# A change to a kernel

A Trainium2 kernel in Tile for eight cores. Each change is traced through the code before it is run; then its result is given, and at the end why.

## The inputs

From the reference program:

~~~python
kernel_name = 'mk_decoder_preln_d1_seqx_r4_f9f6ab'
~~~

The reference program's inputs, by name, type and shape, before any split over the cores:

~~~text
x: bfloat16 [8, 256, 256]
ctx_1024: bfloat16 [8, 256, 256]
L0_attn_Wq: bfloat16 [256, 256]
L0_attn_bq: bfloat16 [256]
L0_attn_Wk: bfloat16 [256, 256]
L0_attn_bk: bfloat16 [256]
L0_attn_Wv: bfloat16 [256, 256]
L0_attn_bv: bfloat16 [256]
L0_attn_Wo: bfloat16 [256, 256]
L0_attn_bo: bfloat16 [256]
L0_xattn_Wq: bfloat16 [256, 256]
L0_xattn_Wk: bfloat16 [256, 256]
L0_xattn_Wv: bfloat16 [256, 256]
L0_xattn_Wfc: bfloat16 [256, 256]
L0_ffn_gamma: bfloat16 [256]
L0_ffn_beta: bfloat16 [256]
L0_ffn_Wg: bfloat16 [8, 256]
L0_ffn_W1: bfloat16 [8, 256, 1024]
L0_ffn_b1: bfloat16 [8, 1024]
L0_ffn_W2: bfloat16 [8, 1024, 256]
L0_ffn_b2: bfloat16 [8, 256]
~~~

## The kernel

This version passes the check below.

~~~python
import numpy as np
import ml_dtypes
from concourse import bass, mybir
from concourse.libnrt import TRN2_NUM_CORES_PER_NODE as NODE
from concourse.libnrt import PhysicalAddress, get_dma_mask_from_physical, logical_to_physical_core_id
from concourse.kernels.custom_comms.operand import DstId, remote_transfer
F32 = mybir.dt.float32
BF = mybir.dt.bfloat16
I32 = mybir.dt.int32
U32 = mybir.dt.uint32
AF = mybir.ActivationFunctionType
OP = mybir.AluOpType
AX = mybir.AxisListType
ET = mybir.EngineType
P = 128
EPS = 1e-5
W = 256
def input_shard_spec():
    ax = ("core_a", "core_b", "hbm")
    return {"x": (ax, None, None), "ctx_1024": (ax, None, None)}
def kernel(tc, ins, outs):
    nc = tc.nc
    with (
        tc.sbuf_pool(name="sb", bufs=1) as sb,
        tc.sbuf_pool(name="rot", bufs=4) as rot,
        tc.psum_pool(name="ps", bufs=6) as ps,
    ):
        body(tc, nc, ins, outs[0], sb, rot, ps)
def body(tc, nc, ins, out, sb, rot, ps):
    V, S, G, T, SY = nc.vector, nc.scalar, nc.gpsimd, nc.tensor, nc.sync
    g = lambda n: ins["L0_" + n]
    cb_ = np.zeros((P, 392), np.float32)
    cb_[:, 0:128] = np.eye(128)
    cb_[:, 128:256] = np.kron(np.eye(8), np.ones((16, 16)))
    cb_[:, 256:264] = np.kron(np.eye(8), np.ones((16, 1)))
    cb_[:, 264:392] = np.triu(np.ones((128, 128)), 1)
    cdram = nc.inline_tensor(cb_.astype(ml_dtypes.bfloat16), name="consts_bf")
    iodram = nc.inline_tensor(np.tile(np.arange(1, W + 1), (P, 1)).astype(ml_dtypes.bfloat16), name="consts_io")
    def bank(dt=F32, shape=None):
        return ps.tile(shape or [P, 512], dt, name="bank", tag="bank")
    def ld(eng, name, shape, src, dt=BF):
        t = sb.tile(shape, dt, name=name)
        eng.dma_start(out=t[:], in_=src)
        return t
    nat = lambda ap: ap.rearrange("(t p) d -> p t d", p=P)
    row = lambda ap: ap.rearrange("(o d) -> o d", o=1)
    S.preload_act_table_set("natural_log_exp_and_others")
    pid = nc.partition_id()
    with tc.manual_schedule():
        def ldT(name, src):
            t = sb.tile([P, 2, 256], BF, name=name)
            SY.dma_start_transpose(out=t[:], in_=src)
            return t
        xs = ld(SY, "xs", [P, 2, 256], nat(ins["x"][0, :, :]))
        cst = ld(S, "cst", [P, 392], cdram[:, :])
        ident, ltri = cst[:, 0:128], cst[:, 264:392]
        wk_n = ld(SY, "wk_n", [P, 2, 256], nat(g("attn_Wk")[:, :]))
        wv_n = ld(SY, "wv_n", [P, 2, 256], nat(g("attn_Wv")[:, :]))
        wq_n = ld(SY, "wq_n", [P, 2, 256], nat(g("attn_Wq")[:, :]))
        cx = ld(SY, "cx", [P, 2, 256], nat(ins["ctx_1024"][0, :, :]))
        wkv = sb.tile([P, 2, 2, 256], BF, name="wkv")
        SY.dma_start(out=wkv[:, :, 0, :], in_=nat(g("xattn_Wk")[:, :]))
        SY.dma_start(out=wkv[:, :, 1, :], in_=nat(g("xattn_Wv")[:, :]))
        wo_n = ld(SY, "wo_n", [P, 2, 256], nat(g("attn_Wo")[:, :]))
        woT = ldT("woT", g("attn_Wo")[:, :])
        qm = sb.tile([P, 2, 256], BF, name="qm")
        SY.dma_start(out=qm[:], in_=nat(g("xattn_Wq")[:, :]))
        wfc = sb.tile([P, 2, 272], BF, name="wfc")
        SY.dma_start(out=wfc[:, :, 0:256], in_=nat(g("xattn_Wfc")[:, :]))
        ones = sb.tile([P, 512], BF, name="ones")
        V.memset(ones[:], 1.0)
        brow = sb.tile([P, 4, 256], BF, name="brow")
        V.memset(brow[:], 0.0)
        vin = sb.tile([P, 256], BF, name="vin")
        V.memset(vin[:], 0.0)
        b2n = sb.tile([P, 256], BF, name="b2n")
        V.memset(b2n[:], 0.0)
        b1t = sb.tile([P, 8, P], BF, name="b1t")
        V.memset(b1t[:], 0.0)
        def brow_ld(i, n):
            G.dma_start(out=brow[0:1, i, :], in_=row(g(n)[:]))
        brow_ld(0, "attn_bk")
        brow_ld(2, "attn_bv")
        brow_ld(1, "attn_bq")
        w1 = [sb.tile([P, 2, 1024], BF, name=f"w1_{e}") for e in range(8)]
        w2 = [sb.tile([P, 8, 256], BF, name=f"w2_{e}") for e in range(8)]
        def w2_ld(e, fs):
            SY.dma_start(out=w2[e][:, fs, :], in_=g("ffn_W2")[e, :, :].rearrange("(k p) d -> p k d", p=P)[:, fs, :])
        for e in range(8):
            SY.dma_start(out=w1[e][:], in_=g("ffn_W1")[e, :, :].rearrange("(k p) f -> p k f", p=P))
            if e == 0:
                wfT = ldT("wfT", g("xattn_Wfc")[:, :])
                iota = ld(SY, "iota", [P, W], iodram[:, :])
            else:
                w2_ld(e - 1, slice(0, 8))
        w2_ld(7, slice(0, 4))
        w2_ld(7, slice(4, 8))
        onef = sb.tile([P, P], F32, name="onef")
        V.memset(onef[:], 1.0)
        ye = [sb.tile([P, 2, W], BF, name=f"ye{i}") for i in range(2)]
        yT = sb.tile([P, 2, 512 + W], BF, name="yT")
        hh = [sb.tile([P, 8, W], BF, name=f"hh{i}") for i in range(2)]
        every = sb.tile([P, 8, 512], BF, name="every")
        fsel = sb.tile([P, 8, W], BF, name="fsel")
        def warm(n):
            pw = bank()
            for _ in range(n):
                T.matmul(pw[:], ones[:, 0:P], ones[:], start=True, stop=True)
        def T2(name, w=256, dt=BF):
            return sb.tile([P, 2, w], dt, name=name)
        mhalf = sb.tile([P, 2], F32, name="mhalf")
        G.memset(mhalf[:], -0.5)
        def cb(name, val):
            t = sb.tile([P, 1], F32, name=name)
            V.memset(t[:], float(val))
            return t[:]
        LN16 = float(0.5 * np.log(65536.0))
        c_eps, c_eps10, c_den = cb("c_eps", EPS), cb("c_eps10", 1e-10 / 1.00001), cb("c_den", 1e-6)
        def rsq(dst, src, bias, tag):
            l = rot.tile(list(src.shape), F32, name="l", tag="rsq" + tag)
            S.activation(l[:], src, AF.Ln, bias=bias)
            S.activation(dst, l[:], AF.Exp, scale=-0.5)
        def transp(src):
            pt = bank(BF, [P, 2, 256])
            for t in range(2):
                for k in range(2):
                    T.transpose(pt[:, k, t * P:(t + 1) * P], src[:, t, k * P:(k + 1) * P], ident)
            return pt
        warm(6)
        mv = sb.tile([P, 2, 2], F32, name="mv")
        rstd = sb.tile([P, 2], F32, name="rstd")
        h, xc = T2("h"), T2("xc")
        hT = sb.tile([P, 2, 2, P], BF, name="hT")
        wkT = T2("wkT")
        sts = []
        for t in range(2):
            st = rot.tile([P, 6], F32, name="st")
            V.bn_stats(st[:], xs[:, t, :])
            sts.append(st)
        for t in range(2):
            V.bn_aggr(mv[:, t, :], sts[t][:])
        rsq(rstd[:], mv[:, :, 1], c_eps, "a")
        brow_ld(3, "attn_bo")
        G.dma_start(out=vin[0:8, :], in_=g("ffn_Wg")[:, :])
        G.dma_start(out=vin[8:9, :], in_=row(g("ffn_gamma")[:]))
        G.dma_start(out=vin[9:10, :], in_=row(g("ffn_beta")[:]))
        G.dma_start(out=b2n[0:8, :], in_=g("ffn_b2")[:, :])
        G.dma_start(out=b1t[0:8, :, :], in_=g("ffn_b1")[:, :].rearrange("e (k f) -> k e f", f=P))
        for t in range(2):
            V.tensor_scalar(xc[:, t, :], xs[:, t, :], mv[:, t, 0:1], None, OP.subtract)
        wqT, wvT, cT = T2("wqT"), T2("wvT"), T2("cT")
        pt = transp(wk_n)
        S.copy(wkT[:], pt[:])
        ptv = transp(wv_n)
        for t in range(2):
            V.tensor_scalar(h[:, t, :], xc[:, t, :], rstd[:, t:t + 1], None, OP.mult)
        for t in range(2):
            ph_ = bank(BF, [P, 2, P])
            for k in range(2):
                T.transpose(ph_[:, k, :], h[:, t, k * P:(k + 1) * P], ident)
            (V.tensor_copy if t == 0 else S.copy)(hT[:, t, :, :], ph_[:])
        S.copy(wvT[:], ptv[:])
        pt = transp(wq_n)
        V.tensor_copy(wqT[:], pt[:])
        small = ps.tile([P, 256], F32, name="small", tag="small", bufs=1)
        o1 = ones[:, 0:P]
        kr, ke, vs, qr, qe = T2("kr"), T2("ke"), T2("vs"), T2("qr"), T2("qe")
        m_ = sb.tile([P, 256], F32, name="phi_m")
        r_ = sb.tile([P, 256], F32, name="phi_r")
        rq = T2("phi_q", dt=F32)
        pk = []
        for t in range(2):
            pk.append(bank())
            for k in range(2):
                T.matmul(pk[t][:, 0:256], hT[:, t, k, :], wkT[:, k, :], start=(k == 0), stop=False)
            T.matmul(pk[t][:, 0:256], o1, brow[:, 0, :], start=False, stop=True)
        ptc = transp(cx)
        pv = [bank(F32, [P, 256]) for _ in range(2)]
        for t in range(2):
            for k in range(2):
                T.matmul(pv[t][:], hT[:, t, k, :], wvT[:, k, :], start=(k == 0), stop=False)
            T.matmul(pv[t][:], o1, brow[:, 2, :], start=False, stop=True)
        for k in range(2):
            for c in range(2):
                T.matmul(small[:, k:k + 1], wo_n[:, c, k * P:(k + 1) * P], ones[:, 0:1], start=(c == 0), stop=(c == 1))
        pq = [bank(F32, [P, 256]) for _ in range(2)]
        for m in range(2):
            for k in range(2):
                T.matmul(pq[m][:], wqT[:, k, m * P:(m + 1) * P], hT[:, :, k, :], start=(k == 0), stop=False)
            T.matmul(pq[m][:], brow[:, 1, m * P:(m + 1) * P], ones[:, 0:256], start=False, stop=True)
        wom = sb.tile([P, 2], F32, name="wom")
        boc, bocc = sb.tile([P, 2], F32, name="boc"), sb.tile([P, 2], F32, name="bocc")
        cols = sb.tile([P, 2, 10], F32, name="cols")
        V.tensor_scalar(m_[:], pk[0][:, 0:256], 0.0, None, OP.min)
        S.activation(r_[:], pk[1][:, 0:256], AF.Relu, scale=-1.0)
        V.tensor_scalar(kr[:, 0, :], pk[0][:, 0:256], 0.0, None, OP.max)
        S.activation(ke[:, 0, :], m_[:], AF.Exp)
        S.activation(ke[:, 1, :], r_[:], AF.Exp, scale=-1.0)
        V.tensor_scalar(kr[:, 1, :], pk[1][:, 0:256], 0.0, None, OP.max)
        V.tensor_copy(vs[:, 0, :], pv[0][:])
        S.copy(vs[:, 1, :], pv[1][:])
        V.tensor_copy(cT[:], ptc[:])
        for m in range(2):
            S.activation(rq[:, m, :], pq[m][:], AF.Relu, scale=-1.0)
        for m in range(2):
            S.activation(qe[:, m, :], rq[:, m, :], AF.Exp, scale=-1.0)
        V.tensor_scalar(wom[:], small[:, 0:2], 1.0 / 256, None, OP.mult)
        V.tensor_scalar(qr[:, 0, :], pq[0][:], 0.0, None, OP.max)
        S.activation(qr[:, 1, :], pq[1][:], AF.Relu)
        bob = sb.tile([P, 2], BF, name="bob")
        wocT = T2("wocT")
        G.tensor_scalar(wocT[:, 0, :], woT[:, 0, :], wom[:, 0:1], None, OP.subtract)
        kvm, kz = T2("kvm", P), T2("kz", P)
        pz = ps.tile([P, 2, P], F32, name="pz", tag="acc", bufs=1)
        kparts = [(x, t) for t in range(2) for x in (kr, ke)]
        for m in range(2):
            for i, (x, t) in enumerate(kparts):
                T.matmul(small[:, 44 + m:45 + m], x[:, t, m * P:(m + 1) * P], ones[:, 0:1], start=(i == 0), stop=(i == 3))
        zs = sb.tile([P, 2], F32, name="zs")
        V.tensor_copy(zs[:], small[:, 44:46])
        mask = cst[:, 128:256]
        for m in range(2):
            V.tensor_scalar(kz[:, m, :], mask, zs[:, m:m + 1], None, OP.mult)
        for m in range(2):
            mm = slice(m * P, (m + 1) * P)
            for i, (x, t) in enumerate(kparts):
                T.matmul(pz[:, m, :], x[:, t, mm], vs[:, t, mm], start=(i == 0), stop=(i == 3))
        for k in range(2):
            T.matmul(small[:, 16 + k * 10:26 + k * 10], vin[:, k * P:(k + 1) * P], ident[:, 0:10], start=True, stop=True)
            T.matmul(small[:, 36 + k:37 + k], brow[:, 3, k * P:(k + 1) * P], ident[:, 0:1], start=True, stop=True)
        V.tensor_copy(cols[:], small[:, 16:36].rearrange("p (k e) -> p k e", k=2))
        V.tensor_copy(boc[:], small[:, 36:38])
        V.tensor_copy(bob[:], boc[:])
        pd = bank(F32, [P, 2, 256])
        for m in range(2):
            for x in (qe, qr):
                T.matmul(pd[:, m, :], kz[:, m, :], x[:, m, :], start=(x is qe), stop=(x is qr))
        den, rd = T2("den", dt=F32), T2("rd", dt=F32)
        for m in range(2):
            S.activation(den[:, m, :], pd[:, m, :], AF.Ln, bias=c_den)
        for m in range(2):
            S.activation(rd[:, m, :], den[:, m, :], AF.Exp, scale=-1.0)
        for m in range(2):
            V.tensor_tensor(kvm[:, m, :], pz[:, m, :], mask, OP.mult)
        gam = sb.tile([P, 2], F32, name="gam")
        gb = sb.tile([P, 2, 17], F32, name="gb")
        G.memset(gb[:, :, 8:9], -1.0 / 4096)
        G.tensor_scalar(gam[:], cols[:, :, 8], float(1.00001 ** -0.5), None, OP.mult)
        bet = cols[:, :, 9]
        for k in range(2):
            G.tensor_scalar(gb[:, k, 0:8], cols[:, k, 0:8], gam[:, k:k + 1], None, OP.mult)
            G.tensor_scalar(gb[:, k, 9:17], cols[:, k, 0:8], cols[:, k, 9:10], None, OP.mult)
        pc = [bank(), None]
        def ctx_kv(t):
            for k in range(2):
                T.matmul(pc[t][:], cT[:, k, t * P:(t + 1) * P], wkv[:, k, :, :].rearrange("p a b -> p (a b)"), start=(k == 0), stop=(k == 1))
        ctx_kv(0)
        pn = bank(F32, [P, 2, 256])
        for m in range(2):
            for x in (qe, qr):
                T.matmul(pn[:, m, :], kvm[:, m, :], x[:, m, :], start=(x is qe), stop=(x is qr))
        for k in range(2):
            T.matmul(small[:, 40:41], o1, bob[:, k:k + 1], start=(k == 0), stop=(k == 1))
        pc[1] = bank()
        ctx_kv(1)
        nk = sb.tile([P, 2], F32, name="nk")
        nkm = sb.tile([P, 2], F32, name="nkm")
        rk = sb.tile([P, 2], BF, name="rk")
        vvs = [rot.tile([P, 256], F32, name="vv") for _ in range(2)]
        V.tensor_copy(vvs[0][:], pc[0][:, 256:512])
        for t in range(2):
            junk = rot.tile([P, 256], F32, name="junk")
            S.activation(junk[:], pc[t][:, 0:256], AF.Square, accum_out=nk[:, t:t + 1])
        S.copy(vvs[1][:], pc[1][:, 256:512])
        oT, prod = T2("oT"), T2("prod")
        gT = sb.tile([P, 2, 2, 17], BF, name="gT")
        V.tensor_scalar(wocT[:, 1, :], woT[:, 1, :], wom[:, 1:2], None, OP.subtract)
        V.scalar_tensor_tensor(bocc[:], small[:, 40:41].to_broadcast([P, 2]), -1.0 / 256, boc[:], OP.mult, OP.add)
        V.tensor_copy(gT[:, 0, :, :], gb[:])
        V.tensor_tensor(gT[:, 1, :, :], gb[:], gT[:, 0, :, :], OP.subtract)
        for m in range(2):
            V.tensor_tensor(oT[:, m, :], pn[:, m, :], rd[:, m, :], OP.mult)
        xT, xsq = T2("x1cT"), T2("xsq")
        pxs = []
        for c in range(2):
            px = bank()
            for t in range(2):
                T.matmul(px[:, t * P:(t + 1) * P], xc[:, t, c * P:(c + 1) * P], ident, start=(t == 0), stop=False, skip_group_check=True)
            pxs.append(px)
        pa = ps.tile([P, 2, 256], F32, name="pa", tag="acc", bufs=1)
        def y1_part(t):
            T.matmul(pa[:, t, :], ident, xs[:, t, :], start=(t == 0), stop=False, skip_group_check=True)
            T.matmul(pa[:, t, :], ident, cx[:, t, :], start=False, stop=False, skip_group_check=True)
            T.matmul(pa[:, t, :], o1, brow[:, 3, :], start=False, stop=False, skip_group_check=True)
        def y1_attn(t):
            for m in range(2):
                T.matmul(pa[:, t, :], oT[:, m, t * P:(t + 1) * P], woT[:, m, :], start=False, stop=(m == 1), skip_group_check=True)
        for m in range(2):
            for c in range(2):
                T.matmul(pxs[c][:, 0:256], wocT[:, m, c * P:(c + 1) * P], oT[:, m, :], start=False, stop=(m == 1), skip_group_check=True)
        y1_part(0)
        gsb = sb.tile([P, 8], F32, name="gsb")
        cbias = sb.tile([P, 8], F32, name="cbias")
        for j in range(2):
            for k in range(2):
                T.matmul(small[:, 48:65], o1, gT[:, j, k, :], start=(j + k == 0), stop=(j + k == 2))
        for m in range(2):
            for j in range(2):
                for k in range(2):
                    T.matmul(small[:, 66 + m * 9:75 + m * 9], wfT[:, k, m * P:(m + 1) * P], gT[:, j, k, 0:9], start=(j + k == 0), stop=(j + k == 2))
        for k in range(2):
            T.matmul(small[:, 208 + k * 8:216 + k * 8], b2n[:, k * P:(k + 1) * P], ident[:, 0:8], start=True, stop=True)
        for y in ye:
            G.memset(y[:], 0.0)
        G.tensor_scalar(nkm[:], nk[:], 1e-24, None, OP.max)
        G.tensor_tensor(rk[:], nkm[:], mhalf[:], OP.pow)
        V.tensor_scalar(xT[:, 0, :], pxs[0][:, 0:256], bocc[:, 0:1], None, OP.add)
        S.activation(xT[:, 1, :], pxs[1][:, 0:256], AF.Identity, bias=bocc[:, 1:2])
        V.tensor_tensor(prod[:, 0, :], pc[0][:, 0:256], vvs[0][:], OP.mult)
        V.tensor_tensor(prod[:, 1, :], pc[1][:, 0:256], vvs[1][:], OP.mult)
        V.tensor_copy(wfc[:, :, 256:265], small[:, 66:84].rearrange("p (m e) -> p m e", m=2))
        V.tensor_scalar(gsb[:], small[:, 48:56], 16.0, None, OP.mult)
        V.tensor_copy(cbias[:], small[:, 57:65])
        V.tensor_tensor(xsq[:, 0, :], xT[:, 0, :], xT[:, 0, :], OP.mult)
        S.activation(xsq[:, 1, :], xT[:, 1, :], AF.Square)
        x2 = T2("x2", dt=F32)
        y1 = T2("y1", dt=F32)
        z = T2("z")
        mv2 = sb.tile([P, 2, 2], F32, name="mv2")
        nq = sb.tile([P, 2], F32, name="nq")
        rn = sb.tile([P, 2], F32, name="rn")
        s2 = sb.tile([P, 2], F32, name="s2")
        s3 = sb.tile([P, 2], F32, name="s3")
        lg = T2("lg", 8, F32)
        r0 = T2("r0", 9, F32)
        poq = [bank(F32, [P, 256]) for _ in range(2)]
        qsq, qk = T2("qsq"), T2("qk")
        for m in range(2):
            for c in range(2):
                T.matmul(poq[m][:], qm[:, c, m * P:(m + 1) * P], xT[:, c, :], start=(c == 0), stop=(c == 1))
        for m in range(2):
            S.activation(qsq[:, m, :], poq[m][:], AF.Square)
        for m in range(2):
            for t in range(2):
                T.matmul(small[:, 96 + m:97 + m], prod[:, t, m * P:(m + 1) * P], rk[:, t:t + 1], start=(t == 0), stop=(t == 1))
        kvc = sb.tile([P, 2], F32, name="kvc")
        V.tensor_copy(kvc[:], small[:, 96:98])
        V.tensor_scalar(qk[:, 0, :], poq[0][:], kvc[:, 0:1], None, OP.mult)
        S.activation(qk[:, 1, :], poq[1][:], AF.Copy, scale=kvc[:, 1:2])
        for u in range(2):
            for c in range(2):
                T.matmul(pxs[1][:, 256 + u:257 + u], xsq[:, c, u * P:(u + 1) * P], ones[:, 0:1], start=(c == 0), stop=(c == 1))
        ve1 = sb.tile([P, 2], F32, name="ve1")
        V.tensor_scalar(ve1[:], pxs[1][:, 256:258], 1.0 / 256, EPS, OP.mult, OP.add)
        y1_part(1)
        y1_attn(0)
        for u in range(2):
            for m in range(2):
                T.matmul(pxs[0][:, 256 + u:257 + u], qsq[:, m, u * P:(u + 1) * P], ones[:, 0:1], start=(m == 0), stop=(m == 1))
        V.scalar_tensor_tensor(nq[:], ve1[:], 1e-24, pxs[0][:, 256:258], OP.mult, OP.max)
        G.tensor_tensor(rn[:], nq[:], mhalf[:], OP.pow)
        y1_attn(1)
        sy0 = sb.tile([P, 1], F32, name="sy0")
        S.activation(y1[:, 0, :], pa[:, 0, :], AF.Identity, accum_out=sy0[:])
        S.copy(y1[:, 1, :], pa[:, 1, :])
        pom = bank(F32, [P, 2, 256])
        for t in range(2):
            for m in range(2):
                T.matmul(pom[:, t, :], qk[:, m, t * P:(t + 1) * P], wfc[:, m, 0:256], start=(m == 0), stop=(m == 1))
        G.tensor_copy(fsel[:], ident[:, 0:8].unsqueeze(2).to_broadcast([P, 8, W]))
        pr = small[:, 112:148].rearrange("p (t e) -> p t e", t=2)
        for t in range(2):
            tt = slice(t * P, (t + 1) * P)
            for m in range(2):
                T.matmul(pr[:, t, 9:18], qk[:, m, tt], wfc[:, m, 256:265], start=(m == 0), stop=(m == 1))
        for t in range(2):
            tt = slice(t * P, (t + 1) * P)
            for j in range(2):
                for k in range(2):
                    T.matmul(pr[:, t, 0:9], cT[:, k, tt], gT[:, j, k, 0:9], start=(j + k == 0), stop=False)
            for j in range(2):
                for k in range(2):
                    T.matmul(pr[:, t, 0:9], xT[:, k, tt], gT[:, j, k, 0:9], start=False, stop=(j + k == 2))
        warm(9)
        st = rot.tile([P, 6], F32, name="st")
        nm = sb.tile([P, 2], F32, name="nm")
        V.tensor_scalar(nm[:, 1:2], sy0[:], -1.0 / 4096, None, OP.mult)
        V.scalar_tensor_tensor(x2[:, 0, :], pom[:, 0, :], rn[:, 0:1], y1[:, 0, :], OP.mult, OP.add)
        V.scalar_tensor_tensor(nm[:, 0:1], pr[:, 0, 17:18], rn[:, 0:1], nm[:, 1:2], OP.mult, OP.add)
        V.scalar_tensor_tensor(x2[:, 1, :], pom[:, 1, :], rn[:, 1:2], y1[:, 1, :], OP.mult, OP.add)
        junk = rot.tile([P, 256], F32, name="junk")
        S.activation(junk[:], x2[:, 0, :], AF.Square, scale=1.0 / 16, bias=nm[:, 0:1], accum_out=mv2[:, 0, 1:2])
        V.tensor_copy(r0[:], pr[:, :, 0:9])
        V.bn_stats(st[:], x2[:, 1, :])
        V.scalar_tensor_tensor(r0[:, 0, :], pr[:, 0, 9:18], rn[:, 0:1], r0[:, 0, :], OP.mult, OP.add)
        V.bn_aggr(mv2[:, 1, :], st[:])
        rsq(s2[:], mv2[:, :, 1], c_eps10, "b")
        V.scalar_tensor_tensor(r0[:, 1, :], pr[:, 1, 9:18], rn[:, 1:2], r0[:, 1, :], OP.mult, OP.add)
        for t in range(2):
            V.scalar_tensor_tensor(r0[:, t, 0:8], gsb[:], r0[:, t, 8:9], r0[:, t, 0:8], OP.mult, OP.add)
        mx = T2("mx", 8, F32)
        ix = T2("ix", 8, U32)
        io8 = sb.tile([P, 8], F32, name="io8")
        V.tensor_scalar(io8[:], iota[:, 0:8], -1.0, None, OP.add)
        for t in range(2):
            V.scalar_tensor_tensor(lg[:, t, :], r0[:, t, 0:8], s2[:, t:t + 1], cbias[:], OP.mult, OP.add)
        nmn, nms = sb.tile([P, 2], F32, name="nmn"), sb.tile([P, 2], F32, name="nms")
        G.tensor_scalar(nmn[:, 0:1], nm[:, 0:1], 16.0, None, OP.mult)
        G.tensor_scalar(nmn[:, 1:2], mv2[:, 1, 0:1], -1.0, None, OP.mult)
        G.tensor_tensor(nms[:], nmn[:], s2[:], OP.mult)
        S.activation(z[:, 0, :], x2[:, 0, :], AF.Identity, scale=s2[:, 0:1], bias=nms[:, 0:1])
        S.preload_act_table_set("gelu_apprx_tanh_and_others")
        G.tensor_scalar(z[:, 1, :], x2[:, 1, :], s2[:, 1:2], nms[:, 1:2], OP.mult, OP.add)
        a3 = sb.tile([P, 2], F32, name="a3")
        c3 = sb.tile([P, 2], F32, name="c3")
        G.tensor_scalar(a3[:], mv2[:, :, 1], EPS, None, OP.add)
        G.tensor_tensor(s3[:], a3[:], mhalf[:], OP.pow)
        G.tensor_scalar(a3[:], s3[:], 1.0, None, OP.add)
        G.tensor_tensor(c3[:], s3[:], nmn[:], OP.mult)
        for t in range(2):
            V.max(mx[:, t, :], lg[:, t, :])
        for t in range(2):
            V.max_index(ix[:, t, :], mx[:, t, :], lg[:, t, :])
        io8b = io8[:].unsqueeze(1).unsqueeze(1).to_broadcast([P, 2, 2, 8])
        oh = sb.tile([P, 2, 2, 8], BF, name="oh")
        V.tensor_tensor(oh[:], io8b, ix[:, :, 0:2].rearrange("p t j -> p j t").unsqueeze(3).to_broadcast([P, 2, 2, 8]), OP.is_equal)
        cs = T2("cs", 24)
        sel = cs[:, :, 16:24]
        V.tensor_tensor(sel, oh[:, 0, :, :], oh[:, 1, :, :], OP.add)
        pp = small[:, 160:208]
        pcnt = bank()
        for j in range(2):
            for t in range(2):
                T.matmul(pcnt[:, 0:8], ones[:, 0:P], oh[:, j, t, :], start=(j + t == 0), stop=(j + t == 2))
        for j in range(2):
            T.matmul(pp[:, 0:16], ltri, oh[:, j, :, :].rearrange("p t e -> p (t e)"), start=(j == 0), stop=False)
        for j in range(2):
            T.matmul(pp[:, 8:16], ones[:, 0:P], oh[:, j, 0, :], start=False, stop=(j == 1))
        pos = T2("pos", 8, F32)
        ci = sb.tile([1, 8], I32, name="ci")
        ci2 = sb.tile([1, 8], I32, name="ci2")
        V.tensor_scalar(ci[0:1, 0:8], pcnt[0:1, 0:8], 1.0, None, OP.max)
        V.scalar_tensor_tensor(pos[:], pp[:, 0:16].rearrange("p (t e) -> p t e", t=2), 1.0, sel, OP.add, OP.mult)
        warm(3)
        WHY = "sums of 0/1 selections of this core's 256 tokens"
        engs = {"pe": (T, ET.PE), "act": (S, ET.Activation), "dve": (V, ET.DVE)}
        r1, r2 = {}, {}
        def load_counts(key):
            eng, et = engs[key]
            k1, kw, k2 = eng.to_reg(1), eng.to_reg(W), eng.to_reg(2)
            _, cnt = nc.values_load_multi_w_load_instructions(ci[0:1, :], engines=[et], min_val=1, max_val=256, skip_runtime_bounds_check_because=WHY)
            for e in range(8):
                r1[key, e], r2[key, e] = eng.shape_register(e), eng.shape_register(8 + e)
            u = [(k1, k1)] * 3
            def move(*es):
                eng.move_shape(
                    [r[key, e] for e in es for r in (r1, r2)],
                    [s for e in es for s in ([(k1, cnt[e])] + u, [(k1, cnt[e]), (kw, k2)] + u[:2])],
                )
            def rest():
                for e in (1, 3, 5):
                    move(e, e + 1)
                move(7)
            move(0)
            return rest
        def d1(ap, key, e):
            return ap.shape_from_register(r1[key, e])
        def d2(ap, key, e):
            return ap.shape_from_register(r2[key, e])
        acc = [None, None]
        def onehot(e, eng):
            pm_ = rot.tile([P, 2, W], BF, name="pm", bufs=8)
            for t in range(2):
                eng.tensor_scalar(pm_[:, t, :], iota[:], pos[:, t, e:e + 1], None, OP.is_equal)
            return pm_
        def gather_mm(e, pm_):
            px = [bank(F32, [P, W]) for _ in range(2)]
            for k in range(2):
                for t in range(2):
                    T.matmul(d1(px[k][:], "pe", e), z[:, t, k * P:(k + 1) * P], d1(pm_[:, t, :], "pe", e), start=(t == 0), stop=(t == 1))
            return px
        def gather_ev(e, px):
            xg = rot.tile([P, 2, W], BF, name="xg", bufs=2)
            V.tensor_scalar(d1(xg[:, 0, :], "dve", e), d1(px[0][:], "dve", e), gam[:, 0:1], bet[:, 0:1], OP.mult, OP.add)
            S.activation(d1(xg[:, 1, :], "act", e), d1(px[1][:], "act", e), AF.Identity, scale=gam[:, 1:2], bias=bet[:, 1:2])
            return xg
        def l1(e, xg, b):
            ph = bank(F32, [P, 2, W])
            T.matmul(d2(ph[:], "pe", e), b1t[:, e, :], d2(fsel[:, 2 * b:2 * b + 2, :], "pe", e), start=True, stop=False, skip_group_check=True)
            for j in range(2):
                f = 2 * b + j
                for k in range(2):
                    T.matmul(d1(ph[:, j, :], "pe", e), w1[e][:, k, f * P:(f + 1) * P], d1(xg[:, k, :], "pe", e), start=False, stop=(k == 1), skip_group_check=True)
            S.activation(d2(hh[e % 2][:, 2 * b:2 * b + 2, :], "act", e), d2(ph[:], "act", e), AF.Gelu_apprx_tanh)
        def l2(e, py, d):
            for f in range(8):
                T.matmul(d1(py[d], "pe", e), w2[e][:, f, d * P:(d + 1) * P], d1(hh[e % 2][:, f, :], "pe", e), start=(f == 0), stop=(f == 7))
        def y_ev(e, py, d):
            if (e, d) == (6, 1):
                V.tensor_scalar(d1(ye[0][:, 1, :], "dve", 6), d1(py[1], "dve", 6), b2c[:, 1, 6:7], None, OP.add)
            else:
                S.activation(d1(ye[e % 2][:, d, :], "act", e), d1(py[d], "act", e), AF.Identity, bias=b2c[:, d, e:e + 1])
        def place(e):
            V.tensor_copy(yT[:, :, bass.ds(off[e], W)], ye[e % 2][:])
        ys = sb.tile([P, 4, 256], BF, name="ys")
        GT = sb.tile([P, 4, 2, P], BF, name="GT")
        ex = T2("ex", 8, F32)
        ssum = sb.tile([P, 2], F32, name="ssum")
        dn = sb.tile([P, 2], F32, name="dn")
        gt = sb.tile([P, 2, 2], F32, name="gt")
        posc = sb.tile([P, 2, 2, 2], F32, name="posc")
        pw = [T2(f"pw{i}", W) for i in range(2)]
        res0, res1 = sb.tile([P, 256], F32, name="res0"), sb.tile([P, 256], BF, name="res1")
        b2c = T2("b2c", 8, F32)
        def prefix():
            V.tensor_tensor_scan(cs[:, 0, 1:9], ones[:, 0:8], cs[:, 0, 16:24], 0.0, OP.mult, OP.add)
            V.tensor_tensor_scan(cs[:, 1, 1:9], ones[:, 0:8], cs[:, 1, 16:24], 0.0, OP.mult, OP.add)
        th = T2("th", 8, F32)
        def softmax_a():
            V.tensor_tensor(th[:], mx[:], mx[:, :, 0:1].to_broadcast([P, 2, 8]), OP.subtract)
        def softmax_b():
            V.tensor_scalar(ex[:], th[:], -1.0, 1.0, OP.mult, OP.add)
            V.reciprocal(ex[:], ex[:])
            V.scalar_tensor_tensor(ex[:], th[:], 1.0, ex[:], OP.add, OP.mult)
            V.tensor_reduce(ssum[:], ex[:], AX.X, OP.add)
        def gates_a():
            offs = sb.tile([P, 8], F32, name="offs")
            pq2 = T2("pq2", 8, F32)
            pr2 = sb.tile([P, 2, 2, 8], F32, name="pr2")
            V.scalar_tensor_tensor(dn[:], ssum[:], 1e-9, ex[:, :, 1], OP.mult, OP.add)
            V.tensor_copy(offs[:], pp[:, 24:32])
            V.tensor_scalar(dn[:], dn[:], 1.0, None, OP.add)
            V.tensor_tensor(pq2[:], pos[:], offs[:].unsqueeze(1).to_broadcast([P, 2, 8]), OP.add)
            V.reciprocal(gt[:, 0, :], dn[:])
            for j in range(2):
                V.tensor_tensor(pr2[:, j, :, :], pq2[:], oh[:, j, :, :], OP.mult)
            V.tensor_tensor(gt[:, 1, :], gt[:, 0, :], ex[:, :, 1], OP.mult)
            V.tensor_reduce(posc[:, 0, :, :], pr2[:], AX.X, OP.add)
            V.tensor_scalar(posc[:, 1, :, :], posc[:, 0, :, :], -256.0, None, OP.add)
        def scat(i, t):
            if True:
                tmp = rot.tile([P, 2, W], BF, name="ptmp", bufs=4)
                for j in range(2):
                    V.tensor_scalar(tmp[:, j, :], iota[:], posc[:, i, j, t:t + 1], gt[:, j, t:t + 1], OP.is_equal, OP.mult)
                G.tensor_tensor(pw[i][:, t, :], tmp[:, 0, :], tmp[:, 1, :], OP.add)
        def scat_t(i):
            pt = bank(BF, [P, 2, 2, P])
            for j in range(2):
                for t in range(2):
                    T.transpose(pt[:, j, t, :], pw[i][:, t, j * P:(j + 1) * P], ident)
            S.copy(GT[:, 2 * i:2 * i + 2, :, :], pt[:])
        def accum(t, j, src, start=False, stop=False):
            T.matmul(acc[t][:], GT[:, j, t, :], src, start=start, stop=stop, skip_group_check=True)
        V.memset(cs[:, :, 0:1], 0.0)
        pm = [None] * 8
        pm[0] = onehot(0, V)
        rest = load_counts("pe")
        px = gather_mm(0, pm[0])
        warm(1)
        rest()
        rest = load_counts("dve")
        rest_a = load_counts("act")
        xg = gather_ev(0, px)
        rest()
        rest_a()
        pm[1] = onehot(1, V)
        pm[2] = onehot(2, V)
        for e in range(4, 8):
            pm[e] = onehot(e, G)
        G.memset(every[:, 0, 0:16], 0.0)
        for e in range(8):
            l1(e, xg, 0)
            l1(e, xg, 1)
            if e < 7:
                px = gather_mm(e + 1, pm[e + 1])
                xgn = gather_ev(e + 1, px)
            if e == 0:
                pm[3] = onehot(3, V)
                V.tensor_copy(b2c[:], small[:, 208:224].rearrange("p (k e) -> p k e", k=2))
                prefix()
                softmax_a()
            if e == 2:
                softmax_b()
            if e == 3:
                gates_a()
            if e in (4, 5):
                for t in range(2):
                    scat(e - 4, t)
            if e == 5:
                for t in range(2):
                    G.tensor_scalar((res0, res1)[t][:], x2[:, t, :], a3[:, t:t + 1], c3[:, t:t + 1], OP.mult, OP.add)
            if e == 6:
                scat_t(0)
            if e > 0:
                if e < 7:
                    py2 = bank(F32, [P, 2, W])
                    py = [py2[:, d, :] for d in range(2)]
                else:
                    py = [bank(F32, [P, W])[:] for _ in range(2)]
                l2(e - 1, py, 0)
            if e < 7:
                l1(e, xg, 2)
            if e == 1:
                for t in range(2):
                    T.matmul(pp[:, 24:32], ones[:, 0:P], cs[:, t, 0:8], start=(t == 0), stop=(t == 1))
                V.tensor_copy(ci2[0:1, :], pp[0:1, 24:32])
                _, off = nc.values_load_multi_w_load_instructions(ci2[0:1, :], engines=[ET.DVE], min_val=0, max_val=512, skip_runtime_bounds_check_because=WHY)
            if e > 0:
                l2(e - 1, py, 1)
                for d in range(2):
                    y_ev(e - 1, py, d)
                place(e - 1)
            if e == 7:
                l1(e, xg, 2)
            l1(e, xg, 3)
            if e == 0:
                S.activation(th[:], th[:], AF.Tanh, scale=0.5)
            if e == 6:
                scat_t(1)
            xg = xgn
        for t in range(2):
            acc[t] = ps.tile([P, 256], F32, name="acc", tag=("acc", "small")[t], bufs=1)
        fin = T2("fin")
        def back(pt, j, d):
            T.transpose(pt[:, d * P:(d + 1) * P], yT[:, d, j * P:(j + 1) * P], ident)
        pb = bank(BF, [P, 2, 256])
        py7 = [bank(F32, [P, W]) for _ in range(2)]
        for fs in (range(4), range(4, 8)):
            for d in range(2):
                for f in fs:
                    T.matmul(d1(py7[d][:], "pe", 7), w2[7][:, f, d * P:(d + 1) * P], d1(hh[1][:, f, :], "pe", 7), start=(f == 0), stop=(f == 7))
        for j in range(2):
            for d in range(2):
                back(pb[:, j, :], j, d)
        T.matmul(acc[1][:], ident, res1[:], start=True, stop=False, skip_group_check=True)
        S.activation(d1(ye[1][:, 0, :], "act", 7), d1(py7[0][:], "act", 7), AF.Identity, bias=b2c[:, 0, 7:8])
        V.tensor_scalar(d1(ye[1][:, 1, :], "dve", 7), d1(py7[1][:], "dve", 7), b2c[:, 1, 7:8], None, OP.add)
        V.tensor_copy(yT[:, :, bass.ds(off[7], W)], ye[1][:])
        pbs = [bank(BF, [P, 256]) for _ in range(2)]
        for d in range(2):
            for j in range(2):
                back(pbs[j], 2 + j, d)
        S.copy(ys[:, 0:2, :], pb[:])
        for t in range(2):
            for j in range(2):
                accum(t, j, ys[:, j, :], start=(t + j == 0))
        S.copy(ys[:, 2, :], pbs[0][:])
        V.tensor_copy(ys[:, 3, :], pbs[1][:])
        for t in range(2):
            for j in (2, 3):
                accum(t, j, ys[:, j, :], stop=(j == 3))
            if t == 0:
                V.tensor_tensor(fin[:, 0, :], acc[0][:], res0[:], OP.add)
            else:
                S.copy(fin[:, 1, :], acc[1][:])
    with tc.collective(replica_groups=[list(range(8))], shared_outs=[every[:]], sems=7) as cc:
        send_to_rank0(tc, cc, every, fin)
    store = lambda eng, b, src: eng.dma_start(out=out[b, :, :].rearrange("(t p) d -> p t d", p=P), in_=src)
    with tc.If(pid == 0):
        store(SY, 0, fin[:])
        for b in (1, 2, 4, 6, 7, 3, 5):
            store(SY if b in (1, 6, 3) else S, b, every[:, b, :].rearrange("p (t d) -> p t d", t=2))
def send_to_rank0(tc, cc, every, fin):
    phys = lambda lg, slot: logical_to_physical_core_id(lg, slot, trn_type="TRN2")
    alike = all(phys(k, 0) == phys(k, 1) for k in range(NODE))
    for arm in tc.SwitchCoreId([ET.Pool], n=NODE if alike else 4 * NODE):
        slot = 0 if alike else arm.node_id_4 & 1
        lg = arm.logical % NODE
        rank = lg % 8
        first = lg - rank
        mask = lambda r: get_dma_mask_from_physical(phys(first + r, slot), phys(first, slot))
        if rank == 0:
            cc.wait_entry_barrier(synchronizes=[every[:]])
            for r in range(1, 8):
                cc.wait_inc(cc.sems[r - 1], bin(mask(r)).count("1"), acquire=[every[:, r, :]])
        else:
            to = PhysicalAddress.from_phys(phys(first, slot))
            cc.remote_dma_fused([
                remote_transfer(
                    dst_ids=[DstId(rid=to.rid, pnc=to.pnc)],
                    dma_engine_mask=mask(rank),
                    remote_sem=cc.sems[rank - 1].sem,
                    src=fin[:].rearrange("p t d -> p (t d)"),
                    dst=every[:, rank, :],
                )
            ])
~~~

## The check

Each version is built for the chip and then run in the instruction-level simulator with its race detector on. The run must end, and the outputs must be finite and agree with the reference within bounds. A version can fail by a data race, a semaphore race, a deadlock, NaN or inf, wrong values, a read of memory that it has not written, or a refusal by the build. The simulator fills memory that was never written with NaN and refuses most reads of bytes that still belong to an earlier tile. Tile gives a tile its slot at its first write; tiles of one tag take their slots in the order in which the code first writes them, while other ready work may be reordered; a deadlock over slots is found when the kernel is built.

## Change 1, to the kernel above

~~~diff
--- before.py
+++ after.py
@@ -276,10 +276,10 @@
         gT = sb.tile([P, 2, 2, 17], BF, name="gT")
         V.tensor_scalar(wocT[:, 1, :], woT[:, 1, :], wom[:, 1:2], None, OP.subtract)
         V.scalar_tensor_tensor(bocc[:], small[:, 40:41].to_broadcast([P, 2]), -1.0 / 256, boc[:], OP.mult, OP.add)
+        for m in range(2):
+            V.tensor_tensor(oT[:, m, :], pn[:, m, :], rd[:, m, :], OP.mult)
         V.tensor_copy(gT[:, 0, :, :], gb[:])
         V.tensor_tensor(gT[:, 1, :, :], gb[:], gT[:, 0, :, :], OP.subtract)
-        for m in range(2):
-            V.tensor_tensor(oT[:, m, :], pn[:, m, :], rd[:, m, :], OP.mult)
         xT, xsq = T2("x1cT"), T2("xsq")
         pxs = []
         for c in range(2):
@@ -287,14 +287,14 @@
             for t in range(2):
                 T.matmul(px[:, t * P:(t + 1) * P], xc[:, t, c * P:(c + 1) * P], ident, start=(t == 0), stop=False, skip_group_check=True)
             pxs.append(px)
-        pa = ps.tile([P, 2, 256], F32, name="pa", tag="acc", bufs=1)
+        pa = [ps.tile([P, 256], F32, name="pa", tag="acc", bufs=1), None]
         def y1_part(t):
-            T.matmul(pa[:, t, :], ident, xs[:, t, :], start=(t == 0), stop=False, skip_group_check=True)
-            T.matmul(pa[:, t, :], ident, cx[:, t, :], start=False, stop=False, skip_group_check=True)
-            T.matmul(pa[:, t, :], o1, brow[:, 3, :], start=False, stop=False, skip_group_check=True)
+            T.matmul(pa[t][:], ident, xs[:, t, :], start=(t == 0), stop=False, skip_group_check=True)
+            T.matmul(pa[t][:], ident, cx[:, t, :], start=False, stop=False, skip_group_check=True)
+            T.matmul(pa[t][:], o1, brow[:, 3, :], start=False, stop=False, skip_group_check=True)
         def y1_attn(t):
             for m in range(2):
-                T.matmul(pa[:, t, :], oT[:, m, t * P:(t + 1) * P], woT[:, m, :], start=False, stop=(m == 1), skip_group_check=True)
+                T.matmul(pa[t][:], oT[:, m, t * P:(t + 1) * P], woT[:, m, :], start=False, stop=(m == 1), skip_group_check=True)
         for m in range(2):
             for c in range(2):
                 T.matmul(pxs[c][:, 0:256], wocT[:, m, c * P:(c + 1) * P], oT[:, m, :], start=False, stop=(m == 1), skip_group_check=True)
@@ -318,9 +318,6 @@
         S.activation(xT[:, 1, :], pxs[1][:, 0:256], AF.Identity, bias=bocc[:, 1:2])
         V.tensor_tensor(prod[:, 0, :], pc[0][:, 0:256], vvs[0][:], OP.mult)
         V.tensor_tensor(prod[:, 1, :], pc[1][:, 0:256], vvs[1][:], OP.mult)
-        V.tensor_copy(wfc[:, :, 256:265], small[:, 66:84].rearrange("p (m e) -> p m e", m=2))
-        V.tensor_scalar(gsb[:], small[:, 48:56], 16.0, None, OP.mult)
-        V.tensor_copy(cbias[:], small[:, 57:65])
         V.tensor_tensor(xsq[:, 0, :], xT[:, 0, :], xT[:, 0, :], OP.mult)
         S.activation(xsq[:, 1, :], xT[:, 1, :], AF.Square)
         x2 = T2("x2", dt=F32)
@@ -342,31 +339,35 @@
             S.activation(qsq[:, m, :], poq[m][:], AF.Square)
         for m in range(2):
             for t in range(2):
-                T.matmul(small[:, 96 + m:97 + m], prod[:, t, m * P:(m + 1) * P], rk[:, t:t + 1], start=(t == 0), stop=(t == 1))
+                T.matmul(pxs[0][:, 260 + m:261 + m], prod[:, t, m * P:(m + 1) * P], rk[:, t:t + 1], start=(t == 0), stop=(t == 1))
+        V.tensor_copy(wfc[:, :, 256:265], small[:, 66:84].rearrange("p (m e) -> p m e", m=2))
+        V.tensor_scalar(gsb[:], small[:, 48:56], 16.0, None, OP.mult)
         kvc = sb.tile([P, 2], F32, name="kvc")
-        V.tensor_copy(kvc[:], small[:, 96:98])
+        V.tensor_copy(kvc[:], pxs[0][:, 260:262])
         V.tensor_scalar(qk[:, 0, :], poq[0][:], kvc[:, 0:1], None, OP.mult)
         S.activation(qk[:, 1, :], poq[1][:], AF.Copy, scale=kvc[:, 1:2])
         for u in range(2):
             for c in range(2):
                 T.matmul(pxs[1][:, 256 + u:257 + u], xsq[:, c, u * P:(u + 1) * P], ones[:, 0:1], start=(c == 0), stop=(c == 1))
+        V.tensor_copy(cbias[:], small[:, 57:65])
         ve1 = sb.tile([P, 2], F32, name="ve1")
         V.tensor_scalar(ve1[:], pxs[1][:, 256:258], 1.0 / 256, EPS, OP.mult, OP.add)
-        y1_part(1)
         y1_attn(0)
         for u in range(2):
             for m in range(2):
                 T.matmul(pxs[0][:, 256 + u:257 + u], qsq[:, m, u * P:(u + 1) * P], ones[:, 0:1], start=(m == 0), stop=(m == 1))
         V.scalar_tensor_tensor(nq[:], ve1[:], 1e-24, pxs[0][:, 256:258], OP.mult, OP.max)
         G.tensor_tensor(rn[:], nq[:], mhalf[:], OP.pow)
-        y1_attn(1)
         sy0 = sb.tile([P, 1], F32, name="sy0")
-        S.activation(y1[:, 0, :], pa[:, 0, :], AF.Identity, accum_out=sy0[:])
-        S.copy(y1[:, 1, :], pa[:, 1, :])
+        S.activation(y1[:, 0, :], pa[0][:], AF.Identity, accum_out=sy0[:])
         pom = bank(F32, [P, 2, 256])
+        pa[1] = bank(F32, [P, 256])
+        y1_part(1)
         for t in range(2):
             for m in range(2):
                 T.matmul(pom[:, t, :], qk[:, m, t * P:(t + 1) * P], wfc[:, m, 0:256], start=(m == 0), stop=(m == 1))
+        y1_attn(1)
+        S.copy(y1[:, 1, :], pa[1][:])
         G.tensor_copy(fsel[:], ident[:, 0:8].unsqueeze(2).to_broadcast([P, 8, W]))
         pr = small[:, 112:148].rearrange("p (t e) -> p t e", t=2)
         for t in range(2):
~~~

### Trace

1. Hunks, in order.
 - H1 moves the two `oT` multiplies ahead of the `gT` copies. It touches `pn`, `rd` and `oT`.
 - H2 replaces one `pa` tile `[P, 2, 256]` (2 KiB, one bank, tag "acc") by `pa[0]` `[P, 256]` with tag "acc" and `pa[1]`, filled in later. The matmuls now write `pa[t][:]`.
 - H3 removes the `wfc`, `gsb` and `cbias` copies out of `small`.
 - H4 moves the kv sums from `small[:, 96:98]` to `pxs[0][:, 260:262]`, puts the three copies back later, takes `pa[1]` from tag "bank", and moves `y1_part(1)`, `y1_attn(1)` and the `y1[:, 1, :]` copy later.

2. H1: does `oT` now read something unwritten? `pn` is complete after its four matmuls, and `rd` is written by the Exp pair further up. `gT` needs only `gb`. The moved lines read nothing written between the two places, and the first readers of `oT`, the `wocT` matmuls, come later. This closes on `S.activation(rd[:, m, :], den[:, m, :], AF.Exp, scale=-1.0)`. One consequence is that `pn` is released a little sooner.

3. H3: are the copies still ahead of their readers? `wfc[:, :, 256:265]` is first read in the `pr[:, t, 9:18]` matmuls, `gsb` in the `r0` update, and `cbias` in `lg`. All three come after the new places. The sources `small[:, 66:84]`, `48:56` and `57:65` are not rewritten in between; the next writers of `small` use columns 112 and up. A later start=True in that bank clears written bits, not data. The copies stay valid.

4. H4, kv sums in `pxs[0]`: do they disturb columns 0:256 or the later `nq` sums?
 - The group in 0:256 ends with the `wocT` matmuls at m=1, before these are issued.
 - For m=0, t=0 starts at column 260 and clears the bank's bits; t=1 adds. For m=1, t=0 clears again at 261, when column 260 is already finished.
 - Matmuls start and complete in program order by the Trainium skill's TensorE page, so no group is open when another starts.
 - The `poq` matmuls need `xT[:, 0, :]`, so the read of `pxs[0][:, 0:256]` has already happened.
 - `kvc` reads 260:262. The sums at 256:258 come afterwards and touch other columns, and Tile serialises two engines on one bank of a tensor. The sums are sound.

5. H2, `pa[0]`: y1_part(0) runs `start=(t == 0)`, which is True, so the bank's bits are cleared and 256 columns are overwritten. Two further adds follow, then four products over y1_attn(0) and nothing else. The Identity activation reads it. The previous holder of the tag, `pz`, was last read by `kvm`, earlier. The next holder, `acc[0]`, comes at the end. Tag "acc" stays at one slot, so the banks are 6 + 1 + 1 = 8.

6. H2 and H4, `pa[1]`: what does its first matmul do? The call is `y1_part(1)`, and its first line is `T.matmul(pa[t][:], ident, xs[:, t, :], start=(t == 0), stop=False, skip_group_check=True)`. With t=1, start is False. The next two lines and y1_attn(1) also carry start=False. Thus no matmul into `pa[1]` clears any bits. Before, halves 0 and 1 shared a bank, and the start of half 0 cleared the bits of the whole 2 KiB, so half 1 overwrote. That clearing matmul now acts on another bank. By the Trainium skill's PSUM page, a matmul without the first flag adds wherever the bit is set, and a group lacking it adds onto whatever an earlier matmul left.

7. Which bits are set in the bank `pa[1]` gets? The "bank" tiles by first write: 1 `pw`, 2–3 transposes, 4–5 `ph_`, 6 transpose, 7–8 `pk`, 9 `ptc`, 10–11 `pv`, 12–13 `pq`, 14 `pd`, 15 `pc[0]`, 16 `pn`, 17 `pc[1]`, 18–19 `pxs`, 20–21 `poq`. `pa[1]` is written 22nd and `pom` 23rd.
 - When `pxs` are placed, `pc[0]`, `pn` and `pc[1]` hold three slots. `pxs` take two of the other three, leaving one more plus that of `pn`, which H1 frees early.
 - `poq` then naturally takes those two. `pa[1]` would follow into a slot of `pc[0]` or `pc[1]`, released by `prod`, or of a finished `poq`.
 - `ctx_kv` has a single start over all 512 columns, so the bits of 0:512 are set. `poq` leaves 0:256 set. In these slots `pa[1]` becomes old data plus the y1 sum.

8. Is there a slot that would hide it? A strict ring of six puts tile 22 where tile 16, `pn`, was. There m=1's start clears the bits of 0:256, and only 256:512 are set again, so `pa[1]` would overwrite by luck. With allocation from a free pool, `pn`'s slot is open before `poq` needs one, and this case is the less likely. The printed lines do not fix the allocator's order.

9. How would the stale sum surface? The leftovers are finite products of `cx` and `wkv`, or query values. They reach `y1[:, 1, :]`, then `x2[:, 1, :]`, its LayerNorm and the residual `res1`. Tokens 128 to 255 on every core would be off by order-one amounts. The group check that could complain is off through `skip_group_check=True`. An accumulating write has no read operand over the old tile, so an ownership refusal is possible but less likely.

10. Does slot order deadlock? `pa[1]` needs one free slot and `pom` another; `pc[0]` and `pc[1]` are released by `prod`, whose inputs do not depend on either. `S.copy(y1[:, 1, :], pa[1][:])` precedes the `x2[:, 1, :]` line that reads it. No cycle appears.

11. Weighing: steps 2 to 5 and 10 close. The missing start on `pa[1]` is the one real fault, with its effect depending on which bank it reuses. The forecast is finite but wrong values in the second half of the tokens; a lucky bank with clear bits is the main way to pass.

Verdict before the run: it gives wrong values (chance of passing: 22 in 100).

### Result

The version read memory that it had not written, or went out of bounds.

~~~text
concourse.bass_interp.WorkerFailure: Worker process crashed during simulation: 1 (exit code 1), 2 (exit code 1), 3 (exit code 1), 4 (exit code 1), 5 (exit code 1), 6 (exit code 1), 7 (exit code 1), 8 (exit code 1)
Worker 1 raised RuntimeError: Attempt to read data for psum tensor bank_503 (id: 26) accessed memory that's potentially conflicting with
- bank_380 (line 40, id: 17)
(The other workers' errors are in this exception's `raised`, and on stderr.)
~~~

## Trying a fix

Step 6 found this fault. Counting PSUM tile calls from one, id 26 is `pa[1]` (`bank_503`) and id 17 is `pc[0]` (`bank_380`, line 40). With start False, the first `y1_part(1)` matmul accumulates, hence reads bytes still marked as `pc[0]`'s. That matmul must start the group.

~~~diff
--- before.py
+++ after.py
@@ -290,5 +290,5 @@
         pa = [ps.tile([P, 256], F32, name="pa", tag="acc", bufs=1), None]
         def y1_part(t):
-            T.matmul(pa[t][:], ident, xs[:, t, :], start=(t == 0), stop=False, skip_group_check=True)
+            T.matmul(pa[t][:], ident, xs[:, t, :], start=True, stop=False, skip_group_check=True)
             T.matmul(pa[t][:], ident, cx[:, t, :], start=False, stop=False, skip_group_check=True)
             T.matmul(pa[t][:], o1, brow[:, 3, :], start=False, stop=False, skip_group_check=True)
~~~

The first matmul now clears the written bits and overwrites all 256 columns of `pa[1]`, so nothing of `pc[0]` is read; the later adds find their own data. `pa[0]` already had start True. The bank holds no other open group, and the tile count stays at 6 + 1 + 1. What remains is a fault hidden later, in the moved `pxs[0]` sums or the slot order, which looks unlikely. Chance of passing: 92 in 100.

The patched version passed the check.

The pass confirms that a starting first matmul on `pa[1]` removes the refusal, and that no second fault lay behind it in this check; the patched version was not run on a chip. The patch cures the fault: it adds no order and gives up no part of the change. `pa[0]` keeps the start it had. The "6 + 1 + 1" in the try counts slots of one bank each, not tiles. That ids count from one stays an inference, though the passing run fits it. The code shows no other group to mend.

## Why change 1 failed

The Trainium skill's PSUM page gives the rule: a matmul without the first flag adds where the written-bit is set and overwrites where it is clear. Before the change both halves of `pa` shared one bank, and half 0's start cleared the bits over that whole bank, so half 1's first matmul overwrote. By the same page a chip placed likewise would add `pc[0]`'s leftovers to y1 without an error (not run).

The trace in hindsight. Steps 6 and 7 found the missing start and listed the slot of `pc[0]`. Step 9 went wrong: "An accumulating write has no read operand over the old tile, so an ownership refusal is possible but less likely." It looked only at the operands `ident` and `xs`. Adding to a set element needs the old element.

The check as printed "refuses most reads of bytes that still belong to an earlier tile", and the simulator follows the written-bits. The bits left set by `ctx_kv`'s 512-column group therefore lead to a refusal at that matmul, before any wrong number reaches `x2`. Step 11 ranked the later symptom, wrong values, above the earlier one.

`skip_group_check=True`, cited in step 9, did not switch off this refusal. Step 8's lucky slot did not occur if the ids are counted from one. Step 5's "four products over y1_attn(0)" is a miscount: the loop `for m in range(2)` in `y1_attn` issues two matmuls, which does not change the step's conclusion. Steps 2, 3, 4 and 10 agree with the pass of the patched version.

To carry over. When an accumulation group is moved out of a bank it shared into a bank of its own, check that its own first matmul starts the group, or that its columns are set to zero before a group without a start. Where the reused bank's bits are set, an accumulating matmul reads its destination, and where those bytes still belong to an earlier tile the simulator refuses it before any value is compared.
